# A change to a kernel

A Trainium2 kernel in Tile for eight cores. Each change is traced through the code before it is run; then its result is given, and at the end why.

## The inputs

From the reference program:

~~~python
kernel_name = 'mk_conv_preact_d2_conv_nhwc16_8150a6'
_drawn_inputs = setup_float32
def setup_float32(seed: int = 0):
    np.random.seed(seed)
    _w = jnp.asarray
    def _rec_inputs():
        import jax
        import jax.numpy as jnp
        _gk = jax.random.key(0)
        x = -7.109e-05 + 0.9999 * jax.random.normal(jax.random.fold_in(_gk, 1), (64, 256, 256, 16), jnp.float32)
        return x
    x = _rec_inputs()
    def _L0_conv_setup():
        import jax, jax.numpy as jnp
        import numpy as np
        from jax import lax
        N, H, W, C = (64, 256, 256, 16)
        O, K = (16, 3)
        key = jax.random.key(0)
        k_in, k_u, k_v, k_w = jax.random.split(key, 4)
        u = jax.random.normal(k_u, (O, K), dtype=jnp.float32) * np.sqrt(2.0 / (O + K)).astype(np.float32)
        v = jax.random.normal(k_v, (O, K), dtype=jnp.float32) * np.sqrt(2.0 / (O + K)).astype(np.float32)
        w = jax.random.normal(k_w, (O, C), dtype=jnp.float32) * np.sqrt(2.0 / (O + C)).astype(np.float32)
        b = jnp.zeros((O,), dtype=jnp.float32)
        inputs = jax.random.normal(k_in, (N, H, W, C), dtype=jnp.float32)
        return {'inputs': inputs, 'u': u, 'v': v, 'w': w, 'b': b}
    _L0_conv_all = _L0_conv_setup()
    _L0_conv_in = {k: v for k, v in _L0_conv_all.items() if k in ('u', 'v', 'w', 'b', )}
    del _L0_conv_all
    def _L1_conv_setup():
        import jax, jax.numpy as jnp
        import numpy as np
        from jax import lax
        N, H, W, C = (64, 256, 256, 16)
        O, K = (16, 3)
        key = jax.random.key(0)
        k_in, k_u, k_v, k_w = jax.random.split(key, 4)
        u = jax.random.normal(k_u, (O, K), dtype=jnp.float32) * np.sqrt(2.0 / (O + K)).astype(np.float32)
        v = jax.random.normal(k_v, (O, K), dtype=jnp.float32) * np.sqrt(2.0 / (O + K)).astype(np.float32)
        w = jax.random.normal(k_w, (O, C), dtype=jnp.float32) * np.sqrt(2.0 / (O + C)).astype(np.float32)
        b = jnp.zeros((O,), dtype=jnp.float32)
        inputs = jax.random.normal(k_in, (N, H, W, C), dtype=jnp.float32)
        return {'inputs': inputs, 'u': u, 'v': v, 'w': w, 'b': b}
    _L1_conv_all = _L1_conv_setup()
    _L1_conv_in = {k: v for k, v in _L1_conv_all.items() if k in ('u', 'v', 'w', 'b', )}
    del _L1_conv_all
    return {
        "x": x,
        "L0_conv_u": _L0_conv_in["u"],
        "L0_conv_v": _L0_conv_in["v"],
        "L0_conv_w": _L0_conv_in["w"],
        "L0_conv_b": _L0_conv_in["b"],
        "L1_conv_u": _L1_conv_in["u"],
        "L1_conv_v": _L1_conv_in["v"],
        "L1_conv_w": _L1_conv_in["w"],
        "L1_conv_b": _L1_conv_in["b"],
    }
def setup_float32(seed=0):
    import zlib
    import numpy as np
    out = dict(_drawn_inputs(seed))
    spreads = {'L0_conv_b': (0.0, 0.1), 'L1_conv_b': (0.0, 0.1)}
    factors = {}
    for name, (base, spread) in spreads.items():
        noise = np.random.default_rng([zlib.crc32(name.encode()), seed]).standard_normal(out[name].shape)
        drawn = base * np.exp(spread * noise) if base else spread * noise
        out[name] = jnp.asarray(drawn.astype(out[name].dtype))
    for name, factor in factors.items():
        out[name] = (out[name] * factor).astype(out[name].dtype)
    return out
def setup_inputs():
    return {k: jnp.asarray(v).astype(jnp.bfloat16) for k, v in setup_float32(0).items()}
~~~

## The kernel

This version passes the check below.

~~~python
from contextlib import ExitStack
import numpy as np
from concourse import mybir, bass
from concourse.libnrt import PhysicalAddress, get_dma_mask_from_physical, logical_to_physical_core_id
F32 = mybir.dt.float32
BF = mybir.dt.bfloat16
ALU = mybir.AluOpType
ACTF = mybir.ActivationFunctionType
POOL = mybir.EngineType.Pool
PERIODS = 9
GRAMS = 1
TAILS = 2
def input_shard_spec():
    return {}
def _tables():
    p = np.arange(128)
    r, wi, c = p // 64, (p // 16) % 4, p % 16
    mc = (c[:, None] == np.arange(16)[None]).astype(np.float32)
    wo = np.arange(6) - 1
    mu = np.zeros((128, 3, 6), np.float32)
    for j in range(3):
        mu[:, j, :] = (wi[:, None] - wo[None] + 1) == j
    mv = np.zeros((128, 3, 3), np.float32)
    for i in range(3):
        for ro in range(2):
            mv[:, i, ro] = (r - ro + 1) == i
        mv[:, i, 2] = np.where(r == 0, i == 2, i == 0)
    mg = ((c // 2)[:, None] == np.arange(8)[None]).astype(np.float32)
    sel = ((c // 2)[:, None] == (c // 2)[None]).astype(np.float32) / 131072
    ident = np.eye(128, dtype=np.float32)
    return np.concatenate([a.reshape(128, -1) for a in (mc, mu, mv, mg, sel, ident)], axis=1)
def kernel(tc, ins, outs):
    nc = tc.nc
    x, out = ins["x"], outs[0]
    ov = out[:].rearrange("n (p r) w c -> n p r (w c)", r=2)
    pid = nc.sync.partition_id()
    tab = _tables()
    tabd = nc.inline_tensor(tab, name="tables")
    groups = [list(range(8))]
    def image(k, r):
        if k < 4:
            return 8 * k + r
        if k < 8:
            return 31 + 7 * (k - 4) + r if r else None
        return {1: 61, 2: 62, 3: 63, 4: 60}.get(r)
    def image_index(k):
        if k < 4:
            return pid + 8 * k
        if k < 8:
            return pid + (31 + 7 * (k - 4))
        return (pid & 3) + 60
    with (
        tc.sbuf_pool(name="const", bufs=1) as const,
        tc.sbuf_pool(name="xp", bufs=1) as xp,
        tc.sbuf_pool(name="op", bufs=1) as op,
        tc.sbuf_pool(name="sm", bufs=2) as sm,
        tc.sbuf_pool(name="sm1", bufs=1) as sm1,
        tc.psum_pool(name="ptp", bufs=2) as ptp,
        tc.psum_pool(name="pcv", bufs=3) as pcv,
        ExitStack() as late,
    ):
        setup_pool = tc.sbuf_pool(name="setup", bufs=1)
        su = setup_pool.__enter__()
        nc.scalar.preload_act_table(ACTF.Sqrt)
        X = {}
        XB = [xp.tile([128, 2, 4096], BF, name=f"x{i}") for i in range(4)]
        def load(k, parts):
            X[k] = XB[k % 4]
            src = x[bass.ds(image_index(k), 1)].rearrange("n (p r) w c -> (n p) r (w c)", r=2)
            def go():
                n = 4096 // parts
                for h in range(parts):
                    nc.sync.dma_start(out=X[k][:, :, h * n : (h + 1) * n], in_=src[:, :, h * n : (h + 1) * n])
            if k < 4:
                go()
            else:
                with tc.If(pid > 0):
                    go()
        load(0, 4)
        T = su.tile([128, tab.shape[1]], F32, name="T")
        nc.scalar.dma_start(out=T[:], in_=tabd[:])
        us = su.tile([128, 2, 16, 3], BF, name="us")
        vs = su.tile([128, 2, 16, 3], BF, name="vs")
        ws = su.tile([128, 2, 16, 16], BF, name="ws")
        bs = su.tile([128, 2, 16], BF, name="bs")
        for L in range(2):
            eng = nc.sync if L else nc.scalar
            for t, nm in ((us, "u"), (vs, "v"), (ws, "w")):
                src = ins[f"L{L}_conv_{nm}"][:, :].flatten().rearrange("(o f) -> o f", o=1)
                eng.dma_start(out=t[:, L].rearrange("p a b -> p (a b)"), in_=src.broadcast_to([128, src.shape[1]]))
            src = ins[f"L{L}_conv_b"][:].rearrange("(o f) -> o f", o=1)
            eng.dma_start(out=bs[:, L], in_=src.broadcast_to([128, 16]))
        for k in range(1, 4):
            load(k, 2)
        o = 0
        mc = T[:, o : o + 16]
        o += 16
        mu = T[:, o : o + 18].rearrange("p (j w) -> p j w", j=3)
        o += 18
        mv = T[:, o : o + 9].rearrange("p (i r) -> p i r", i=3)
        o += 9
        mgt = const.tile([128, 8], F32, name="mgt")
        nc.gpsimd.tensor_copy(out=mgt[:], in_=T[:, o : o + 8])
        o += 8
        sel = const.tile([128, 128], F32, name="sel")
        nc.gpsimd.tensor_copy(out=sel[:], in_=T[:, o : o + 128])
        o += 128
        ident = const.tile([128, 128], BF, name="ident")
        nc.gpsimd.tensor_copy(out=ident[:], in_=T[:, o : o + 128])
        diag = const.tile([128, 64], F32, name="diag")
        nc.gpsimd.tensor_tensor(out=diag[:], in0=T[:, o : o + 64], in1=T[:, o + 64 : o + 128], op=ALU.add)
        ones = const.tile([128, 128], BF, name="ones")
        nc.gpsimd.memset(ones[:], 1.0 / 64)
        onesf = const.tile([128, 128], F32, name="onesf")
        nc.gpsimd.memset(onesf[:], 1.0 / 128)
        epst = const.tile([128, 1], F32, name="epst")
        nc.gpsimd.memset(epst[:], 1e-5)
        CUTS = {3: (0, 2, 4, 6), 2: (0, 4, 8), 4: (0, 2, 4, 6, 8), 5: (0, 2, 4, 6, 7, 8)}
        wts = {}
        for n, cuts in CUTS.items():
            wts[n] = const.tile([128, n], F32, name=f"wt{n}")
            for i in range(n):
                nc.gpsimd.memset(wts[n][:, i : i + 1], (cuts[i + 1] - cuts[i]) / 16.0)
        junk = const.tile([128, 2, 128, 2], BF, name="junk")
        XTs = [const.tile([128, 64, 132], BF, name=f"xt{i}") for i in range(2)]
        for xt in XTs:
            nc.gpsimd.memset(xt[:, :, 1:2], 0.0)
            nc.gpsimd.memset(xt[:, :, 130:131], 0.0)
        Ws, brow = [], []
        def build_weights(L):
            wm = su.tile([128, 16, 16], F32, name="wm")
            nc.gpsimd.tensor_tensor(out=wm[:], in0=ws[:, L], in1=mc.unsqueeze(1).broadcast_to([128, 16, 16]), op=ALU.mult)
            A = su.tile([128, 16], F32, name="A")
            for h in (8, 4, 2):
                nc.gpsimd.tensor_tensor(out=wm[:, :, :h], in0=wm[:, :, :h], in1=wm[:, :, h : 2 * h], op=ALU.add)
            nc.gpsimd.tensor_tensor(out=A[:], in0=wm[:, :, 0], in1=wm[:, :, 1], op=ALU.add)
            U = su.tile([128, 6, 16], F32, name="U")
            V = su.tile([128, 3, 16], F32, name="V")
            for dst, m, src, n in ((U, mu, us, 6), (V, mv, vs, 3)):
                for j in range(3):
                    a = m[:, j, :].unsqueeze(2).broadcast_to([128, n, 16])
                    b = src[:, L, :, j].unsqueeze(1).broadcast_to([128, n, 16])
                    if j == 0:
                        nc.gpsimd.tensor_tensor(out=dst[:], in0=a, in1=b, op=ALU.mult)
                    else:
                        t = su.tile([128, 6, 16], F32, name="tmpw")
                        nc.gpsimd.tensor_tensor(out=t[:, :n], in0=a, in1=b, op=ALU.mult)
                        nc.gpsimd.tensor_tensor(out=dst[:], in0=dst[:], in1=t[:, :n], op=ALU.add)
            nc.gpsimd.tensor_tensor(out=V[:], in0=V[:], in1=A[:].unsqueeze(1).broadcast_to([128, 3, 16]), op=ALU.mult)
            W = const.tile([128, 3, 6, 16], BF, name=f"W{L}")
            for rr in range(3):
                nc.gpsimd.tensor_tensor(out=W[:, rr], in0=U[:], in1=V[:, rr].unsqueeze(1).broadcast_to([128, 6, 16]), op=ALU.mult)
            br = const.tile([128, 16], BF, name=f"br{L}")
            nc.gpsimd.tensor_copy(out=br[:], in_=bs[:, L])
            Ws.append(W)
            brow.append(br)
        with tc.manual_schedule(engines={POOL}):
            build_weights(0)
            build_weights(1)
        def finish_norm(me):
            var = sm.tile([128, 1], F32, name="var")
            nc.vector.scalar_tensor_tensor(out=var[:], in0=me[:, 0:1], scalar=me[:, 0:1], in1=me[:, 1:2], op0=ALU.mult, op1=ALU.subtract)
            nc.vector.tensor_scalar(out=var[:], in0=var[:], scalar1=-1.0, scalar2=0.0, op0=ALU.mult, op1=ALU.max)
            sd = sm.tile([128, 1], F32, name="sd")
            nc.scalar.activation(out=sd[:], in_=var[:], func=ACTF.Sqrt, bias=epst[:])
            return sd
        def finish_norm2(me, sd, pool=sm, tag=""):
            rs = pool.tile([128, 1], F32, name="rs" + tag)
            nc.vector.reciprocal(out=rs[:], in_=sd[:])
            nb = pool.tile([128, 1], F32, name="nb" + tag)
            nc.vector.scalar_tensor_tensor(out=nb[:], in0=me[:, 0:1], scalar=-1.0, in1=rs[:], op0=ALU.mult, op1=ALU.mult)
            return rs, nb
        def transposes(k, i, tp=None):
            tp = ptp.tile([128, 8, 128], BF, name="tp")[:] if tp is None else tp
            for b in range(8):
                for r in range(2):
                    nc.tensor.transpose(out=tp[64 * r : 64 * r + 64, b], in_=X[k][:, r, (8 * i + b) * 64 : (8 * i + b + 1) * 64], identity=ident[:])
            return tp
        def raw_transposes(k, wide):
            return [transposes(k, 0), transposes(k, 1), transposes(k, 2, wide[:, 0]), transposes(k, 3, wide[:, 1])]
        class Gram:
            def __init__(self, k, ps, col=0, banks=(0, 1)):
                self.x, self.k = X[k], k
                self.half = [ps[64 * r : 64 * r + 64, banks[r], col : col + 65] for r in range(2)]
            def mm(self, lo, hi, start=False):
                for b in range(lo, hi):
                    cols = [self.x[:, r, b * 64 : (b + 1) * 64] for r in range(2)]
                    for r in range(2):
                        nc.tensor.matmul(self.half[r][:, 0:64], lhsT=cols[r], rhs=cols[r], start=start and b == lo, stop=b == 63, skip_group_check=True)
                    for r in range(2):
                        nc.tensor.matmul(self.half[r][:, 64:65], lhsT=cols[r], rhs=ones[:, 0:1], start=False, stop=b == 63, skip_group_check=True)
            def extract(self, sums):
                prod = sm1.tile([128, 64], F32, name="prod")
                for r in range(2):
                    h = slice(64 * r, 64 * r + 64)
                    nc.vector.tensor_scalar(out=sums[h, 0:1], in0=self.half[r][:, 64:65], scalar1=64.0, scalar2=None, op0=ALU.mult)
                    nc.vector.scalar_tensor_tensor(
                        out=prod[h], in0=self.half[r][:, 0:64], scalar=1.0, in1=diag[h], op0=ALU.mult, op1=ALU.mult,
                        accum_out=sums[h, 1:2],
                    )
            def finish(self, mep):
                me = sm.tile([128, 2], F32, name="me")
                nc.vector.tensor_copy(out=me[:], in_=mep)
                self.rs, self.nb = finish_norm2(me, finish_norm(me), sm1, str(self.k))
        def spread(sums, mep):
            nc.tensor.matmul(mep, lhsT=sel[:], rhs=sums, start=True, stop=True)
        sums = sm1.tile([128, 4], F32, name="sums")
        gps = pcv.tile([128, 2, 512], F32, name="gram", tag="cps")
        gram0 = Gram(0, gps)
        gram0.mm(0, 64, start=True)
        raw0 = [transposes(0, i) for i in range(2)]
        gram0.extract(sums)
        mep = pcv.tile([128, 2], F32, name="mep", tag="cps")
        spread(sums[:, :2], mep[:])
        gram0.finish(mep[:])
        setup_pool.__exit__(None, None, None)
        slp = late.enter_context(tc.sbuf_pool(name="sl", bufs=1, reuse_waits="tile"))
        SLOTS = [[slp.tile([128, 2048], BF, name=f"slot{i}_{r}") for r in range(1, 8)] for i in range(3)]
        OCS = [op.tile([128, 2048], BF, name=f"oc{i}") for i in range(4)]
        class Stats:
            def __init__(self, L, k, parts, nact):
                self.gram = None
                self.xt, self.cuts, self.P, self.nact, self.n = X[k], CUTS[parts], parts, nact, 8 - nact
                own, tag = (sm, "1") if L else (sm1, f"0{k % 3}")
                self.bn = own.tile([128, 8, parts, 6], F32, name="bn" + tag)
                self.st = own.tile([128, 2, 8, 2 * parts], F32, name="st" + tag)
                if nact:
                    nc.vector.memset(self.st[:, :, self.n :], 0.0)
            def src(self, g, part):
                v = self.xt[:].rearrange("p r (w c) -> p r w c", c=16)
                return v[:, :, 32 * self.cuts[part] : 32 * self.cuts[part + 1], 2 * g : 2 * g + 2]
            def dve(self, part):
                return [lambda g=g: nc.vector.bn_stats(out=self.bn[:, g, part, :], in_=self.src(g, part)) for g in range(self.n)]
            def act(self, part):
                w = 32 * (self.cuts[part + 1] - self.cuts[part])
                def one(g, f, i):
                    nc.scalar.activation(
                        out=junk[:, :, :w], in_=self.src(g, part), func=f, scale=(1.0 / 1024, 1.0 / 32)[i],
                        accum_out=self.st[:, i, g, part : part + 1],
                    )
                return [lambda g=g, i=i, f=f: one(g, f, i) for g in range(self.n, 8) for i, f in enumerate((ACTF.Identity, ACTF.Square))]
            def p1(self):
                n, P = self.n, self.P
                t = self.bn[:, :n].rearrange("p g h (e s) -> p g h e s", s=3)
                m2 = self.bn[:, :n].rearrange("p g h (e s) -> p (g h e) s", s=3)[:, :, 2]
                s0 = self.st[:, 0, :n].rearrange("p g (h e) -> p g h e", e=2)
                s1 = self.st[:, 1, :n].rearrange("p g k -> p (g k)")
                nc.vector.tensor_tensor(out=s0, in0=t[:, :, :, :, 1], in1=wts[P][:].unsqueeze(1).unsqueeze(3).broadcast_to([128, n, P, 2]), op=ALU.mult)
                sq = sm1.tile([128, 80], F32, name="sq")
                sqv = sq[:, : n * 2 * P]
                nc.vector.tensor_tensor(out=sqv.rearrange("p (g h e) -> p g h e", g=n, h=P), in0=t[:, :, :, :, 1], in1=s0, op=ALU.mult)
                nc.vector.scalar_tensor_tensor(out=s1, in0=m2, scalar=1.0 / 1024, in1=sqv, op0=ALU.mult, op1=ALU.add)
            def mm(self, at=None):
                w = 32 * self.P
                if at is not None:
                    self.ps = at
                else:
                    self.ps = ptp.tile([128, 160], F32, name="pstat", tag="tp")[:]
                nc.tensor.matmul(self.ps[:, :w], lhsT=onesf[:], rhs=self.st[:].rearrange("p a g b -> p (a g b)"), start=True, stop=True)
            def p2a(self):
                w = 32 * self.P
                pr = sm1.tile([128, 160], F32, name="pr")
                v = lambda t: t[:, :w].rearrange("p (a g b) -> p a g b", a=2, g=8)
                msk = mgt[:].unsqueeze(1).unsqueeze(3).broadcast_to([128, 2, 8, 2 * self.P])
                nc.vector.tensor_tensor(out=v(pr), in0=v(self.ps), in1=msk, op=ALU.mult)
                self.me = sm.tile([128, 2], F32, name="me")
                nc.vector.tensor_reduce(out=self.me[:], in_=pr[:, :w].rearrange("p (a x) -> p a x", a=2), op=ALU.add, axis=mybir.AxisListType.X)
            def p2b(self):
                if self.gram:
                    nc.vector.tensor_tensor(out=self.me[:], in0=self.me[:], in1=self.more, op=ALU.add)
                self.sd = finish_norm(self.me)
            def p2(self):
                self.p2a()
                self.p2b()
            def p3(self):
                self.rs, self.nb = finish_norm2(self.me, self.sd)
        ST = {}
        def evacuate(L, k, i, tp, on_dve=False):
            s = ST[L, k]
            if on_dve:
                nc.vector.tensor_scalar(out=XTs[L][:, 8 * i : 8 * i + 8, 2:130], in0=tp, scalar1=s.rs[:], scalar2=s.nb[:], op0=ALU.mult, op1=ALU.add)
                return
            nc.scalar.activation(out=XTs[L][:, 8 * i : 8 * i + 8, 2:130], in_=tp, func=ACTF.Identity, scale=s.rs[:], bias=s.nb[:])
        def blocks(g):
            for bi in range(-1, 9):
                b = 8 * g + bi
                if 0 <= b < 64:
                    a, z = max(-1, -4 * bi), min(4, 31 - 4 * bi)
                    yield b, (4 * bi + a) * 16, (4 * bi + z + 1) * 16, a + 1, z + 2
        def conv_halves(L, g, ps):
            W, XT = Ws[L], XTs[L]
            br = brow[L][:].unsqueeze(1).broadcast_to([128, 32, 16])
            nc.tensor.matmul(ps[:, 0], lhsT=ones[64:128, :], rhs=br[64:128], start=True, stop=False, skip_group_check=True)
            nc.tensor.matmul(ps[:, 1], lhsT=ones[0:64, :], rhs=br[0:64], start=True, stop=False, skip_group_check=True)
            for b, c0, c1, a, z in blocks(g):
                nc.tensor.matmul(ps[:, 0, c0:c1], lhsT=XT[64:128, b, 1:129], rhs=W[64:128, 2, a:z].rearrange("p a b -> p (a b)"), start=False, stop=False, skip_group_check=True)
                nc.tensor.matmul(ps[:, 1, c0:c1], lhsT=XT[0:64, b, 3:131], rhs=W[0:64, 2, a:z].rearrange("p a b -> p (a b)"), start=False, stop=False, skip_group_check=True)
        def conv_main(L, g, ps):
            W, XT = Ws[L], XTs[L]
            jobs = list(blocks(g))
            for n, (b, c0, c1, a, z) in enumerate(jobs):
                for ro in range(2):
                    nc.tensor.matmul(ps[:, ro, c0:c1], lhsT=XT[:, b, 2:130], rhs=W[:, ro, a:z].rearrange("p a b -> p (a b)"), start=False, stop=n == len(jobs) - 1, skip_group_check=True)
        def finish_layer(L, k, g, ps, oc):
            sl = slice(g * 512, (g + 1) * 512)
            if L == 0:
                o = X[k][:, :, sl]
            elif k < 2 and g < 2:
                o = oc[:, g % 2 * 1024 : g % 2 * 1024 + 1024].rearrange("p (r c) -> p r c", r=2)
            else:
                o = oc[:].rearrange("p (r c) -> p r c", r=2)[:, :, (g % 2) * 512 : (g % 2 + 1) * 512]
            nc.vector.scalar_tensor_tensor(out=o, in0=ps[:], scalar=0.0, in1=X[k][:, :, sl], op0=ALU.max, op1=ALU.add)
        turn = [0]
        def gather(k, c, n, oc):
            senders = [r for r in range(1, 8) if image(k, r) is not None]
            parts = [(1, 2), (4, 5), (6, 3), (7,)] if turn[0] == 0 else [(1, 2), (3, 4, 5, 6, 7)]
            parts = [[r for r in p if r in senders] for p in parts]
            slots = SLOTS[turn[0] % 3]
            turn[0] += 1
            with tc.collective(replica_groups=groups, sems=len(parts), shared_outs=[s[:] for s in slots], stream=f"s{turn[0] % 2}", alternate_barrier_sems=True) as cc:
                for arm in tc.SwitchCoreId([POOL]):
                    rank = arm.logical % 8
                    base = arm.logical - rank
                    phys = [logical_to_physical_core_id(base + r, arm.node_id_4, trn_type="TRN2") for r in range(8)]
                    me = arm.pa.phys
                    if rank in senders:
                        pa = PhysicalAddress.from_phys(phys[0], node_id=arm.node_id_4)
                        cc.remote_dma(
                            slots[rank - 1][:, : 2 * n],
                            oc,
                            remote_sem=cc.sems[[rank in p for p in parts].index(True)],
                            pid=pa.pnc,
                            routing_id=pa.rid,
                            dma_engine_mask=get_dma_mask_from_physical(me, phys[0]),
                        )
                    else:
                        cc.wait_entry_barrier(synchronizes=[s[:] for s in slots])
                        if rank == 0:
                            for sem, p in zip(cc.sems, parts):
                                if p:
                                    tot = sum(bin(get_dma_mask_from_physical(phys[r], me)).count("1") for r in p)
                                    cc.wait_inc(sem, tot, acquire=[slots[r - 1][:] for r in p])
            def store(r, src):
                nc.sync.dma_start(out=ov[image(k, r), :, :, c : c + n], in_=src.rearrange("p (r c) -> p r c", r=2))
            with tc.If(pid == 0):
                if image(k, 0) is not None:
                    store(0, oc)
                for r in sum(parts, []):
                    store(r, slots[r - 1][:, : 2 * n])
        def slots():
            A = [(0, k, g) for k in range(PERIODS) for g in range(8)]
            B = [(1, k, g) for k in range(PERIODS) for g in range(8)]
            seq = [(a, None) for a in A[:8]]
            lead = [0, 2, 2, 3] + [5] * (PERIODS - 4)
            for k in range(GRAMS):
                seq += [(None, None)] * 2 + [(None, b) for b in B[8 * k : 8 * k + 4]]
                seq += list(zip(A[8 * k + 8 : 8 * k + 12], B[8 * k + 4 : 8 * k + 8]))
                seq += [(a, None) for a in A[8 * k + 12 : 8 * k + 16]]
            lead = [0, 2, 3, 4] + [5] * (PERIODS - 4)
            i, j = 8 * GRAMS + 8, 8 * GRAMS
            while i < len(A) or j < len(B):
                a = A[i] if i < len(A) else None
                k = j // 8
                b = B[j] if j < len(B) and (i >= 8 * (k + 1) + lead[k] or not a) else None
                if k in (1, 2, 3) and b and j % 8 < (0, 3, 2, 2)[k]:
                    a = None
                seq.append((a, b))
                i += a is not None
                j += b is not None
            return seq
        LA = 2
        seq = slots()
        where = {j: t for t, pair in enumerate(seq) for j in pair if j}
        early = {j: max(0, t - LA) for j, t in where.items()}
        for k in range(1, GRAMS + 1):
            early[0, k, 0] = where[0, k, 0] - 1
        for L, k, g in sorted(where):
            if g:
                early[L, k, g] = max(0, min(early[L, k, g], where[L, k, g - 1] - 1))
        pend = {"dve": [], "act": []}
        credit = {"dve": 0.0, "act": 0.0}
        def push(L, k, part):
            s = ST[L, k]
            d = early[L, k, 0]
            n = s.cuts[part + 1] - s.cuts[part]
            pend["dve"].extend((d, 0.07 + 0.1335 * n, f) for f in s.dve(part))
            pend["act"].extend((d, 0.13 + 0.13 * n, f) for f in s.act(part))
        def take(e, t, time):
            p = pend[e]
            p.sort(key=lambda x: x[0])
            credit[e] = min(credit[e], 0.5) + time
            while p and (credit[e] > 0.2 or p[0][0] <= t):
                credit[e] -= p[0][1]
                p.pop(0)[2]()
        def new_stats0(k):
            if GRAMS < k < PERIODS:
                ST[0, k] = Stats(0, k, 2, 4 if k > 5 else 3)
                for part in range(2):
                    push(0, k, part)
        def prepare(js):
            tps = [transposes(j[1], j[2]) for j in js]
            for j, tp in zip(js, tps):
                evacuate(*j, tp)
        order = {mybir.EngineType.PE, mybir.EngineType.DVE, mybir.EngineType.Activation}
        with tc.manual_schedule(engines=order):
            psums, oc, done_early = {}, {}, set()
            ST[0, 0] = gram0
            for i in range(2):
                evacuate(0, 0, i, raw0[i], 1 - i)
            for t, pair in enumerate(seq):
                now = [j for j in pair if j]
                nxt = sorted(j for j, at in early.items() if at == t and j[:2] + (min(j[2], 2),) not in ((0, 0, 0), (0, 0, 1)))
                nxt = [j for j in nxt if j not in done_early]
                starts = [j for j in nxt if j[2] == 0 and j != (0, 0, 0)]
                if not now:
                    credit["dve"] = credit["act"] = 0.0
                for j in starts:
                    take("dve", t, 0)
                    take("act", t, 0)
                    if j[:2] not in [(1, k) for k in range(TAILS)] and (j[0] == 1 or j[1] > GRAMS):
                        ST[j[:2]].p1()
                prepare([j for j in nxt if j not in starts])
                for L, k, g in now:
                    psums[L] = pcv.tile([128, 2, 512], F32, name="cps")
                    conv_halves(L, g, psums[L])
                if starts and not now:
                    nx2 = [j[:2] + (i,) for j in starts for i in range(1, 4)]
                    wide = pcv.tile([128, 2, 8, 128], BF, name="wide", tag="cps")
                    tail = pcv.tile([128, 2, 512], F32, name="tail", tag="cps")
                    ST[starts[0][:2]].gram = Gram(starts[0][1], tail, 0, (0, 0))
                    s = ST[starts[0][:2]]
                    raw = list(zip(starts + nx2, raw_transposes(starts[0][1], wide)))
                    done_early.update(nx2)
                    s.gram.mm(48, 56, start=True)
                    aside = pcv.tile([128, 2, 512], F32, name="aside", tag="cps")
                    s.mm(at=aside[:, 1])
                    s.gram.mm(56, 64)
                    s.gram.extract(sums[:, :2])
                    s.p2a()
                    s.more = tail[:, 1, 0:2]
                    spread(sums[:, :2], s.more)
                    nk = starts[0][1] + 1
                    ST[0, nk] = Gram(nk, aside, 0, (0, 0))
                    ST[0, nk].mm(0, 24, start=True)
                    s.p2b()
                    s.p3()
                    for j, tp in raw:
                        evacuate(*j, tp, 1 - j[2] % 2)
                tailed = [j for j in starts if now and j[0] == 1 and j[1] < TAILS]
                if now:
                    for j in tailed:
                        tail = ptp.tile([128, 512], F32, name="tail", tag="tp")
                        s = ST[j[:2]]
                        s.gram = Gram(j[1], tail[:].unsqueeze(1), 0, (0, 0))
                        s.gram.mm(48, 64, start=True)
                        s.mm(at=tail[:, 128:])
                        s.gram.extract(sums[:, :2])
                        s.p2a()
                    for j in starts:
                        if j[0] == 0 and j[1] <= GRAMS or j in tailed:
                            continue
                        ST[j[:2]].mm()
                        take("dve", t, 0.6)
                        ST[j[:2]].p2()
                        take("dve", t, 0.6)
                        ST[j[:2]].p3()
                    prepare([j for j in starts if j not in tailed])
                for L, k, g in now:
                    conv_main(L, g, psums[L])
                for j in tailed:
                    s = ST[j[:2]]
                    s.more = s.ps[:, 160:162]
                    spread(sums[:, :2], s.more)
                    s.p2b()
                    s.p3()
                    prepare([j])
                if now in [[(1, k, 1)] for k in range(GRAMS)]:
                    ST[0, now[0][1] + 1].mm(24, 64)
                if now in [[(1, k, 2)] for k in range(GRAMS)]:
                    mep = ptp.tile([128, 2], F32, name="mep", tag="tp")
                    spread(sums[:, :2], mep[:])
                take("dve", t, 0 if not now or now in ([(1, 0, 0)], [(1, 0, 1)]) else 2.1 - 1.2 * len(starts) if len(now) == 2 else 1.3)
                take("act", t, 0 if not now else 1.9 if len(now) == 2 else 0.95)
                if now in [[(0, k, 7)] for k in range(TAILS)]:
                    k = now[0][1]
                    take("dve", early[1, k, 0], 0)
                    take("act", early[1, k, 0], 0)
                    ST[1, k].p1()
                for L, k, g in now:
                    if L == 1 and g % 2 == 0:
                        oc["t"] = OCS[(4 * k + g // 2) % 4]
                    finish_layer(L, k, g, psums[L], oc.get("t"))
                    if L == 0:
                        parts = 3 if k < TAILS else 5 if k <= 3 else 2
                        if (1, k) not in ST:
                            ST[1, k] = Stats(1, k, parts, 2 if k <= 3 else 1)
                        if g + 1 in CUTS[parts]:
                            push(1, k, CUTS[parts].index(g + 1) - 1)
                        if g == (3 if k + 2 in (5, 6) else 7):
                            new_stats0(k + 2)
                    else:
                        if k < 2 and g < 2:
                            gather(k, g * 512, 512, oc["t"][:, g % 2 * 1024 : g % 2 * 1024 + 1024])
                        elif g % 2 == 1:
                            gather(k, g // 2 * 1024, 1024, oc["t"][:])
                        if g == 7 and k + 4 < PERIODS:
                            load(k + 4, 2)
                        if k < GRAMS and g == 1:
                            ST[0, k + 1].extract(sums[:, :2])
                        if k < GRAMS and g == 2:
                            ST[0, k + 1].finish(mep[:])
~~~

## The check

Each version is built for the chip and then run in the instruction-level simulator with its race detector on. The run must end, and the outputs must be finite and agree with the reference within bounds. A version can fail by a data race, a semaphore race, a deadlock, NaN or inf, wrong values, a read of memory that it has not written, or a refusal by the build. The simulator fills memory that was never written with NaN and refuses most reads of bytes that still belong to an earlier tile. Tile gives a tile its slot at its first write; tiles of one tag take their slots in the order in which the code first writes them, while other ready work may be reordered; a deadlock over slots is found when the kernel is built.

## Change 1, to the kernel above

~~~diff
--- before.py
+++ after.py
@@ -201,7 +201,7 @@
             def finish(self, mep):
                 me = sm.tile([128, 2], F32, name="me")
                 nc.vector.tensor_copy(out=me[:], in_=mep)
-                self.rs, self.nb = finish_norm2(me, finish_norm(me), sm1, str(self.k))
+                self.rs, self.nb = finish_norm2(me, finish_norm(me), sm1, "g" + str(self.k))
         def spread(sums, mep):
             nc.tensor.matmul(mep, lhsT=sel[:], rhs=sums, start=True, stop=True)
         sums = sm1.tile([128, 4], F32, name="sums")
@@ -219,7 +219,7 @@
         OCS = [op.tile([128, 2048], BF, name=f"oc{i}") for i in range(4)]
         class Stats:
             def __init__(self, L, k, parts, nact):
-                self.gram = None
+                self.gram, self.L = None, L
                 self.xt, self.cuts, self.P, self.nact, self.n = X[k], CUTS[parts], parts, nact, 8 - nact
                 own, tag = (sm, "1") if L else (sm1, f"0{k % 3}")
                 self.bn = own.tile([128, 8, parts, 6], F32, name="bn" + tag)
@@ -273,7 +273,7 @@
                 self.p2a()
                 self.p2b()
             def p3(self):
-                self.rs, self.nb = finish_norm2(self.me, self.sd)
+                self.rs, self.nb = finish_norm2(self.me, self.sd, sm, str(self.L))
         ST = {}
         def evacuate(L, k, i, tp, on_dve=False):
             s = ST[L, k]
@@ -417,8 +417,13 @@
                 for j in starts:
                     take("dve", t, 0)
                     take("act", t, 0)
-                    if j[:2] not in [(1, k) for k in range(TAILS)] and (j[0] == 1 or j[1] > GRAMS):
+                    if j[0] == 1 and j[1] >= TAILS:
                         ST[j[:2]].p1()
+                ahead = [ST[0, k] for k in range(GRAMS + 1, PERIODS) if early[0, k, 0] == t + 1]
+                if ahead:
+                    take("dve", t + 1, 0)
+                    take("act", t + 1, 0)
+                    ahead[0].p1()
                 prepare([j for j in nxt if j not in starts])
                 for L, k, g in now:
                     psums[L] = pcv.tile([128, 2, 512], F32, name="cps")
@@ -457,7 +462,7 @@
                         s.gram.extract(sums[:, :2])
                         s.p2a()
                     for j in starts:
-                        if j[0] == 0 and j[1] <= GRAMS or j in tailed:
+                        if j[0] == 0 or j in tailed:
                             continue
                         ST[j[:2]].mm()
                         take("dve", t, 0.6)
@@ -467,6 +472,9 @@
                     prepare([j for j in starts if j not in tailed])
                 for L, k, g in now:
                     conv_main(L, g, psums[L])
+                for s in ahead:
+                    s.mm()
+                    s.p2a()
                 for j in tailed:
                     s = ST[j[:2]]
                     s.more = s.ps[:, 160:162]
@@ -509,3 +517,6 @@
                             ST[0, k + 1].extract(sums[:, :2])
                         if k < GRAMS and g == 2:
                             ST[0, k + 1].finish(mep[:])
+                for s in ahead:
+                    s.p2b()
+                    s.p3()
~~~

### Trace

1. Hunks in order.
   - `Gram.finish` names its tiles `rsg{k}`/`nbg{k}` in `sm1` (bufs 1).
   - `Stats.__init__` stores `self.L`.
   - `p3` names its tiles `rs0/nb0` or `rs1/nb1` in `sm` (bufs 2), replacing the shared `rs/nb`.
   - The p1 condition in the step loop keeps only layer 1 with `k >= TAILS`. A new list `ahead` picks layer-0 stats with `early[0, k, 0] == t + 1`, flushes `take(..., t + 1, 0)` and runs `p1`.
   - The starts loop skips every layer-0 start.
   - After `conv_main`, `ahead` runs `mm` (`pstat`, tag `tp` of `ptp`) and `p2a`.
   - At the end of the step, `ahead` runs `p2b` and `p3`.

2. The schedule by hand. Steps 0-7 are A0-7, 8-9 are empty, 10-13 are (1,0,0..3), 14-17 pair A8-11 with (1,0,4..7), 18-21 are A12-15. With the second `lead`, A16-18 take 22-24, (1,1,0..2) take 25-27 alone, and pairs A19-23 take 28-32. A24-26 take 33-35, (1,2,0..1) take 36-37, pairs A27-32 take 38-43. A33-35 take 44-46, (1,3,0..1) take 47-48, pairs A36-41 take 49-54. A42-44 take 55-57, then pairs run from A45 at 58 onward.
   - Layer-0 starts: k=2 at 22, 3 at 33, 4 at 43, 5 at 53, 6 at 61, 7 at 69, 8 at 77.
   - `early` is two less: 20, 31, 41, 51, 59, 67, 75. So `ahead` is non-empty at 19, 30, 40, 50, 58, 66, 74, one k each.

3. Does `ST[0, k]` exist when the comprehension reads it? `new_stats0(k)` runs at (0,k-2,7), or (0,k-2,3) for k=5,6.
   - k=2: step 7, used at 19. k=3: step 21, used at 30. k=4: step 32, used at 40.
   - k=5: A27 at step 38, used at 50. k=6: A35 at step 46, used at 58.
   - k=7: A47 at step 60, used at 66. k=8: A55 at step 68, used at 74.
   The comprehension evaluates `ST[0, k]` only for the matching k, so no missing key.

4. Are all statistics written before `p1` reads `bn` and `mm` reads `st`? Each entry is pushed with `d = early[0, k, 0]`, which equals t+1. `take` sorts and runs every entry with `p[0][0] <= t`, called here with t+1, so both parts are emitted on DVE and ACT before `p1`. The tail columns come from the `memset` and the `accum_out` writes. For X: `load(4)` is at step 17, `load(5)` at 32, `load(6)` at 43, `load(7)` at 54, `load(8)` at 65, each before its Stats creation (32, 38, 46, 60, 68). The reads therefore follow tracked writes.

5. Could the earlier flush pull a layer-1 closure ahead of its data? `push(1, k, part)` follows `finish_layer` for the cut, so a closure in `pend` has its producer already emitted. Closed.

6. Do the layer-0 evacuations find their scales? At step 20, `prepare` evacuates (0,2,0) with `s.rs`; the `p3` that set it ran at the end of step 19. For g=1, `early` is at least `early` of g=0 plus one, so no evacuation precedes. Grams k=0,1 set theirs in `finish`: k=0 in the setup, k=1 at step 12, before `early[0,1,0]` = 13. Skipping `j[0] == 0` drops no one: k>=2 all have an `ahead` step, and layer 1's condition is the former one restated.

7. Slots of `rs0`: k=2 is written at 19, k=3 at 30, k=4 at 40. (0,2,7) is A23 at step 32, with `early` 30, so its evacuation is emitted at 30 before `p3` for k=3, which has the second slot anyway. The reuse at 40 follows all readers of k=2 in program order. `rs1` alternates by period in the same way: at most two neighbouring periods are live. Had the old shared two-slot tag remained, layers would have interleaved; separate tags remove that question.

8. `me`, `var`, `sd`, `pr`, `sq`: could more than two `me` be live? Layer-1 starts fall at `early` 8, 23, 34, 45, 56, 64, 72, 80. None coincides with 19, 30, 40, 50, 58, 66, 74, and step 12's `finish` does not either. So in an `ahead` step only one `me` is open, from `p2a` to `p3` in that step. `pr` and `sq` are used and consumed on DVE in sequence.

9. PSUM: does `pstat` starve in `ptp` (two slots)? At step 19 `prepare` takes one `tp`, evacuated by ACT before `conv_main` consumes XT. Then `mm` takes a slot after `conv_main` and `p2a` reads it directly. No `tail` or `mep` is live there (steps 23 and 12). Every release precedes its waiting writer in program order on the PE, DVE and ACT queues, so no cycle forms. `ptp` 2 banks plus `pcv` 3 tiles of 2 banks is 8 banks, unchanged. `pstat` has its own bank, so `p2a` on DVE does not share one with the PE's next transposes; reuse carries Tile's wait.

10. New neighbours: `p2b` and `p3` now come after `finish_layer` on DVE and the Sqrt after `take("act")`. The Sqrt reads `var` from DVE, and `reciprocal` reads `sd` from ACT; both are ordinary tracked tiles. PE meets the result through XT and through the `tp` slots that the evacuations free. No back edge.

11. SBUF in bytes per partition, padding to 32.
   - const 38016 (XT 33792, the rest 4224), xp 65536, op 16384, slots 86016: 205952.
   - `sm`: five small tags 160, `bn1` 960, `st1` 640, times 2: 3520.
   - `sm1`: sums 32, prod 256, four Gram scalars 128, sq 320, pr 640, three `bn0x` 1152, three `st0x` 768: 3296.
   The former total is 212768. The change adds one `rs` and one `nb` tag, two slots each: 128, giving 212896. The Trainium skill's SBUF page gives 224 KiB less 16 KiB of scratch, 212992, so 96 bytes remain. The Gram rename adds none. The printed tiles fit; anything the builder itself reserves is not shown.

12. Weighing: values use the same statistics and formulas, only one step sooner. The riskiest new access is `p1`/`mm` reading `bn` and `st` a step early; `take("dve", t + 1, 0)` and its ACT twin close it. The remaining doubt is the 96-byte margin, which would show as a build refusal. The forecast is that it passes.

Verdict before the run: it passes the check (chance of passing: 82 in 100).

### Result

The version was refused by the build.

~~~text
ValueError: Not enough space for pool "sl" with 84 kb per partition, max_allocated=0 in MemoryType.SB. There was 83.9375 kb per partition left
Pool allocated at kernel.py:248
~~~

## Trying a fix

The message says that pool `sl` asks for 84 kb, 86016 bytes (21 slots of 4096), and finds 83.9375 kb, 85952: it is 64 bytes short. The version before fitted. In `sm`, two slots per tag, it had one `rs` and one `nb`; `p3` with `str(self.L)` makes four tags of them, so 2 tags x 2 slots x 32 = 128 bytes more. That line set the fault off; step 11's margin of 96 bytes did not exist. A repair must return at least 64 bytes. Keeping layer 0 in `sm1` under one new pair of tags would return exactly 64 and leave none. The Gram tiles `rsg0`, `nbg0`, `rsg1`, `nbg1` are idle after periods 0 and 1; layer 0 taking them by parity returns all 128 and still has two slots.

~~~diff
--- before.py
+++ after.py
@@ -220,5 +220,5 @@
         class Stats:
             def __init__(self, L, k, parts, nact):
-                self.gram, self.L = None, L
+                self.gram, self.L, self.k = None, L, k
                 self.xt, self.cuts, self.P, self.nact, self.n = X[k], CUTS[parts], parts, nact, 8 - nact
                 own, tag = (sm, "1") if L else (sm1, f"0{k % 3}")
@@ -274,5 +274,6 @@
                 self.p2b()
             def p3(self):
-                self.rs, self.nb = finish_norm2(self.me, self.sd, sm, str(self.L))
+                pool, tag = (sm, "1") if self.L else (sm1, f"g{self.k % 2}")
+                self.rs, self.nb = finish_norm2(self.me, self.sd, pool, tag)
         ST = {}
         def evacuate(L, k, i, tp, on_dve=False):
~~~

`sm` returns to five small tags and `sm1` keeps four Gram scalars, so the former total is back and `sl` should see 86080 bytes, 64 more than it asks for. The new risk is slot reuse: `p3` for k=2 at step 19 follows the last evacuation of period 0, k=3 at 30 follows that of period 1 at 19, and later periods reuse at distance two likewise. The earlier statistics themselves remain unrun, a smaller doubt. Chance of passing: 88 in 100.

The patched version passed the check.

The pass confirms that the pool now fits and that the earlier statistics, which the refusal had hidden, hold in the check; the patched version was not run on a chip. It does not print the space left, so 86080 remains a count. The patch cures the fault. Layer 0 keeps two slots by parity and the scales still come a step early; only a separate pair of `sm` tags for layer 0 is given up.

## Why change 1 failed

The deciding rule, that a pool must fit in the bytes left, comes from the message; the 32-byte padding is Tile's, and each tag pays it once per slot. The same `SLOTS` line was protected before the change because both layers shared the tags `rs` and `nb`, which left 64 bytes spare by that arithmetic. The `g` in `Gram.finish` only renames four tiles of `sm1`. No program exists.

The trace in hindsight. Step 11 went wrong. Its tile sum, 212896, recounts correctly and its 128 bytes of growth are right, but "so 96 bytes remain" assumes that the printed tiles are all that occupies 212992 bytes. The SBUF page says only about 208 KiB is usable. The message puts the shortage at 64, so 160 of those 212992 bytes are not accounted for by the printed tiles; whether something else holds them or the total is smaller is not shown. The code did show that the passing kernel had at most 224 bytes spare by the same sum and that the change spends 128 of them. That called for a much lower chance than 82. Step 12 did name the build refusal as the remaining doubt, and the patched version bears out its view that the values would hold.

Step 2 also slips: with `lead[1]` equal to 2, layer 1 of period 1 may start once `i` reaches 18, so A16-17 take 22-23, (1,1,0..2) take 24-26 and A18-22 pair at 27-31. Hence `early[1, 1, 0]` is 22, not step 8's 23, the `tail` that step 9 puts at 23 is at 22 too, and `load(5)` falls at 31, not step 4's 32. Step 8's list also leaves out `early[1, 8, 0]`, which is 88. Step 6's "plus one" for g=1 holds only from k = 2 on; for k = 0 and 1 the two values are equal, and `finish` has already set their scales. The `ahead` steps stay the same and no collision appears.

To carry over. When a change splits a shared tag in a nearly full SBUF, multiply each new tag's bytes, padded to 32, by `bufs`. A margin of about a hundred bytes counted from printed tiles alone is not proof of a fit.
